# A change to a kernel

A Trainium2 kernel in raw Bass for eight cores. Each change is traced through the code before it is run; then its result is given, and at the end why.

## The inputs

From the reference program:

~~~python
kernel_name = 'mk_seq_preln_d1_jaxref_1024_325dd4'
def setup_inputs(seed: int = 0):
    np.random.seed(seed)
    _w = jnp.asarray
    def _L0_attn_setup():
        import jax, jax.numpy as jnp
        import numpy as np
        DIM = 1024
        HEADS = 16
        GROUPS = 4
        DIM_HEAD = 64
        INNER = HEADS * DIM_HEAD
        KV_DIM = 2 * DIM_HEAD * GROUPS
        B, N = (4, 2048)
        EPS = 1e-06
        def _layernorm(x, scale, bias, eps=EPS):
            mu = jnp.mean(x, axis=-1, keepdims=True)
            var = jnp.mean(jnp.square(x - mu), axis=-1, keepdims=True)
            return (x - mu) * jax.lax.rsqrt(var + eps) * scale + bias
        key = jax.random.key(seed)
        ks = jax.random.split(key, 10)
        lecun = lambda k, shape: jax.random.normal(k, shape, jnp.float32) * (1.0 / np.sqrt(shape[0]))
        return {'x': jax.random.normal(ks[0], (B, N, DIM), jnp.float32), 'ln_scale': jnp.ones((DIM,), jnp.float32), 'ln_bias': jnp.zeros((DIM,), jnp.float32), 'Wq': lecun(ks[1], (DIM, INNER)), 'Wkv': lecun(ks[2], (DIM, KV_DIM)), 'qn_scale': jnp.ones((DIM_HEAD,), jnp.float32), 'qn_bias': jnp.zeros((DIM_HEAD,), jnp.float32), 'kn_scale': jnp.ones((DIM_HEAD,), jnp.float32), 'kn_bias': jnp.zeros((DIM_HEAD,), jnp.float32), 'Wout': lecun(ks[3], (INNER, DIM))}
    _L0_attn_in = _L0_attn_setup()
    def _L0_ffn_setup():
        import jax, jax.numpy as jnp
        import numpy as np
        EMBED_DIM = 1024
        HIDDEN = 4 * EMBED_DIM
        BATCH, SEQ = (4, 4096)
        EPS = 1e-05
        def _quant_weight(w):
            s = jnp.clip(jnp.mean(jnp.abs(w)), EPS, None)
            wq = jnp.clip(jnp.round(w / s), -1.0, 1.0) * s
            return w + jax.lax.stop_gradient(wq - w)
        def _quant_act(x):
            scale = 127.0 / jnp.clip(jnp.max(jnp.abs(x), axis=-1, keepdims=True), EPS, None)
            xq = jnp.clip(jnp.round(x * scale), -128.0, 127.0) / scale
            return x + jax.lax.stop_gradient(xq - x)
        def _bitlinear(x, w):
            return jnp.einsum('bsi,oi->bso', _quant_act(x), _quant_weight(w))
        key = jax.random.key(seed)
        k1, k2, k3 = jax.random.split(key, 3)
        x = jax.random.normal(k1, (BATCH, SEQ, EMBED_DIM), dtype=jnp.float32)
        w1 = jax.random.normal(k2, (HIDDEN, EMBED_DIM), dtype=jnp.float32) * (1.0 / np.sqrt(EMBED_DIM))
        w2 = jax.random.normal(k3, (EMBED_DIM, HIDDEN), dtype=jnp.float32) * (1.0 / np.sqrt(HIDDEN))
        return {'x': x, 'w1': w1, 'w2': w2}
    _L0_ffn_in = _L0_ffn_setup()
    _d = {
        "L0_attn_x": _L0_attn_in["x"],
        "L0_attn_ln_scale": _L0_attn_in["ln_scale"],
        "L0_attn_ln_bias": _L0_attn_in["ln_bias"],
        "L0_attn_Wq": _L0_attn_in["Wq"],
        "L0_attn_Wkv": _L0_attn_in["Wkv"],
        "L0_attn_qn_scale": _L0_attn_in["qn_scale"],
        "L0_attn_qn_bias": _L0_attn_in["qn_bias"],
        "L0_attn_kn_scale": _L0_attn_in["kn_scale"],
        "L0_attn_kn_bias": _L0_attn_in["kn_bias"],
        "L0_attn_Wout": _L0_attn_in["Wout"],
        "L0_ffn_w1": _L0_ffn_in["w1"],
        "L0_ffn_w2": _L0_ffn_in["w2"],
    }
    _x0 = _d["L0_attn_x"]
    _d["L0_attn_x"] = jax.random.normal(jax.random.fold_in(jax.random.key(seed), 1), (16, 2048, 1024), dtype=_x0.dtype)
    del _x0
    return _d
~~~

## The kernel

This version passes the check below. Parts that the changes do not touch are left out, as marked.

~~~python
import numpy as np
import ml_dtypes
from contextlib import ExitStack
import concourse.bass as bass
import concourse.mybir as mybir
from concourse.bass_utils import run_bass_kernel_spmd
from concourse.alu_op_type import AluOpType as OP
F32 = mybir.dt.float32
BF16 = mybir.dt.bfloat16
F16 = mybir.dt.float16
F8 = mybir.dt.float8e4
I32 = mybir.dt.int32
AF = mybir.ActivationFunctionType
AX = mybir.AxisListType
NSEQ, N, D, NH, NG, DH, HID = 2, 2048, 1024, 16, 4, 64, 4096
NT = NSEQ * N // 128
NB = NSEQ * N // 512
RND = 1536.0
SPLIT = 1.9375 / 0.5
SIGN_AND_TWO = -0x3F3F3F40
TABLES = "natural_log_exp_and_others"
SLOTS = {"SG": 6, "LK": 8, "LX": 4, "LAO": 2, "OUT": 4, "SPL": 4, "HTD": 2}
DMA = ("CONST", "SG", "SH", "LK", "LX", "LAO", "AOS", "OUT", "SPL", "LXT", "WRO", "WRQ", "WQS", "WOS", "YTD", "HTD")
TILES = {1: (0, 3), 2: (3, 7), 3: (7, 11), 4: (11, 15), 5: (15, 19), 6: (19, 23), 7: (23, 27), 8: (27, 32)}
STAGE = {2: 4, 3: 8, 4: 12, 5: 16, 6: 20}
SH_SLOT = (0, 1, 2, 3, 0, 1, 2, 4, 0, 1, 4, 0, 4, 0, 4, 0)
PROLOGUE_BANKS = tuple(range(6))
STEADY_BANKS = (0, 1)
TAIL_BANKS = tuple(range(8))
DIRECT = 27
PE_JOBS = ("XT", "KV", "KT", "Q", "QT", "WO", "F1", "F2", "WS")
SHARED = ("XN", "XTE", "KVE", "QE", "WA")
STARTUP = {
    "pe": """
        XT0.0 XT0.1 XT0.2 XT0.3 KV0 KV+0 KV1 KV+1 KV2 KV3 KV+2 KV+3 XT1.0 XT1.1 XT1.2 XT1.3 Q0.0 Q0.1 Q+0.0
        Q1.0 Q+0.1 Q1.1 Q+1.0 Q+1.1 XT2.0 XT2.1 XT2.2 KV4 XT2.3 KV+4 KV5 KT0 KV+5 KV6 Q2.0 KV+6 Q2.1 Q+2.0
        KV7 Q+2.1 Q3.0 KV+7 Q+3.0 Q3.1 QT0 Q+3.1 XT3.0 XT3.1 QT1 XT3.2 XT3.3 QT2 KV8 KV+8 KV9 KT1 KV10 KV+9
        KV11 KV+10 QT3 KV+11 S S S PV S PV KV12 S KV+12 KV13 S KV+13 KV14 S KV15 KV+14 PV KV+15 KT2 S PV
        XT4.0 PV PV S PV S PV XT4.1 XT4.2 S PV XT4.3 KT3 S PV KV16 KV+16 S PV S PV XT5.0 KV17 S PV XT5.1
        KV+17 S PV S PV XT5.2 S PV XT5.3 S KV18 PV S PV KV+18 KV19 S PV S PV KV+19 S PV S PV XT6.0 XT6.1 S PV
        XT6.2 XT6.3 S PV S PV S PV S PV S PV S PV S PV S PV S PV KV20 S PV S PV KV21 S PV S PV KV+20 S PV S
# ... lines 42 to 62 left out
    "dve": """
        BN0 BN1 BN2 BN3 BND0 NM0 WKC0 BNE0 WKC1 BN4 XTE0.3 BN5 BN6 WQM0 BN7 WQM1 NM1 WQM2 XN5 WQM3 BN8 XTE1.3
        BN9 KRD0 BN10 KRD1 BN11 KRD2 BN12 NM2 KRD3 BN13 XN10 QE1.1 BN14 QRD0 BN15 KVE4 QN0 QRD1 KRD4 NM3 KRD5
        XN15 KVE6 QN1 QE2.0 KRD6 QE2.1 KTE0 QE3.0 QRD2 QTE0 KRD7 QN2 QTE1 XTE3.2 QRD3 QTE2 KVE8 QN3 KRD8 KTE1
        BN16 KRD9 BN17 QTE3 KRD10 BN18 KRD11 BN19 BN20 NM4 BN21 KVE12 BN22 XN18 KRD12 BN23 KRD13 KVE15 KRD14
        KTE2 KRD15 BN24 NM5 BN25 XTE4.2 BN26 KTE3 XN23 XN20 BN27 KRD16 WA1.0 XTE5.1 NM6 KVE17 WA1.1 NRM0 XN25
        XN27 KRD17 KVE18 WA1.5 BN28 KRD18 BN29 XTE6.1 BN30 XTE6.3 BN31 KRD19 WA1.2 NM7 WA1.7 XN30 WA1.4 NRM1
        WA1.3 WA1.6 KVE20 KRD20 WA1.8 KRD21 KVE22 WA1.11 KRD22 WA1.10 KRD23 KTE4 NRM2 WA1.13 XTE7.3 WA1.12
        WA1.9 WA0.1 KVE24 KRD24 KVE25 WA0.2 KRD25 WA1.14 KRD26 WA0.3 NRM3 KTE5 KRD27 WA0.0 WA1.15 WA0.8 KRD28
        WA0.4 KRD29 WA0.5 KTE6 KVE30 WA0.7 NRM4 KRD30 KVE31 WA0.6 KRD31 WA0.9 WSE1 QE4.0 WA0.12 QE4.1 WA0.11
        QRD4 NRM5 QE5.0 QE5.1 QN4 KTE7 QRD5 WA0.14 QN5 QE6.0 WA0.15 QE6.1 WA0.10 QRD6 WA0.13 QE7.0 QE7.1 NRM6
        QN6 QRD7 QTE4 WSE0 QN7 QTE5 WT0.0 QTE6 WT0.1 QTE7
    """,
    "pool": """
        ONES0 XN2 XN1 XN3 KSQ0 KSQ1 WQC0 WQC1 WQC2 WQC3 KSQ2 KSQ3 XN11 QSQ0 KN0 KN1 KN2 KN3 QSQ1 KSQ4 KSQ5
        XN12 XN14 KSQ6 XN13 QSQ2 KSQ7 QSQ3 KN4 KN5 KN6 KN7 KSQ8 KSQ9 KSQ10 KSQ11 KN8 KN9 KN10 KN11 XN16 XN17
        KSQ12 XN19 KSQ13 KSQ14 KSQ15 KN12 KN13 KN14 KN15 XN21 XN22 KSQ16 KSQ17 XN24 XN26 KSQ18 KSQ19 XN28
        XN31 XN29 KN16 KN17 KN18 KN19 KSQ20 KSQ21 KSQ22 KSQ23 KN20 KN21 KN22 KN23 KSQ24 KSQ25 KSQ26 KSQ27
        KN24 KN25 KN26 KN27 KSQ28 KSQ29 KSQ30 KSQ31 KN28 KN29 KN30 KN31 QSQ4 QSQ5 QSQ6 QSQ7
    """,
    "sp": """
        LK0 LK1 LK2 LK3 CONST0 SG0 SG1 LK4 LK5 LK6 LK7 SG2 SG3 SG4 SG5 LK8 LK9 LK10 LK11 LK12 LK13 LK14 LK15
        SPL1 SG6 SG7 SG8 SPL2 SG9 LK16 LK17 LK18 LK19 LK20 LK21 LK22 LK23 SPL3 WOS0 WQS0 LK24 LK25 LK26 LK27
        SG11 SG10 SPL4 SG14 SG15 SG12 LK28 LK29 LK30 LK31 SPL5 SG17 SPL6 SG13 SG16 SH7 SG18 SG21 SG20 SG23
        SG22 SG19 SG27 SPL7 SG28 SG24 SG29 SG26 SG25 SG34 SG30 SG31 SG33 SG32 SG35 LXT1 SH0 SG38 SG37 SG40
        SG36 SG39 SG41 SG48 SG49
    """,
}
def chunk(j):
    return 10 + j if j < 6 else j - 6
class Plan:
    def __init__(self):
        self.order = {e: [] for e in ("pe", "act", "dve", "pool", "sp")}
        self.count = {}
        self.value = {}
        self.bank = {}
        self.before = {}
        self.held = {}
        self.banks = PROLOGUE_BANKS
        self.first = {}
        self.turn = 0
        self.due = []
        self.now = 0
    def put(self, engine, kind, *ix):
        name = kind + (str(ix[-1] % SLOTS[kind]) if kind in SLOTS else
                       str(SH_SLOT[ix[-1]]) if kind == "SH" else "_" + engine if kind in SHARED else "")
        self.count[name] = self.count.get(name, 0) + 1
        self.value[(kind, *ix)] = (name, self.count[name] * (16 if kind in DMA else 1))
        self.order[engine].append((kind, *ix))
        if kind in PE_JOBS:
            k = self.banks[self.turn % len(self.banks)]
            self.turn += 1
            self.bank[(kind, *ix)] = k
            self.before[(kind, *ix)] = self.held.get(k)
            self.held[k] = (kind, *ix)
    def at(self, delay, engine, kind, *ix):
        self.due.append((self.now + delay, engine, kind, *ix))
    def flush(self, until=None):
        left = []
        for k, (when, *job) in enumerate(self.due):
            if until is not None and tuple(until) in self.value:
                left = left + self.due[k:]
                break
            if when <= self.now or until is not None:
                self.put(*job)
            else:
                left.append((when, *job))
        self.due = left
    def need(self, *job):
        if job not in self.value:
            self.flush(until=job)
        assert job in self.value, job
def make_plan():
    pl = Plan()
    put, at = pl.put, pl.at
    def tick():
        pl.now += 1
        pl.flush()
    def gap(cost):
        return (cost, list)
    def q(T, h, k=None):
# ... lines 144 to 146 left out
            put("pe", "Q", T, h)
        if k == 0:
            return
        pl.order["pe"].append(("Q+", T, h))
        put("dve", "QE", T, h)
        if h == 1:
            put("pool", "QSQ", T)
            at(2, "dve", "QRD", T)
            at(3, "act", "RQ", T)
            at(4, "dve", "QN", T)
    def qt(T):
        pl.need("QN", T)
        put("pe", "QT", T)
        put("dve", "QTE", T)
    def lao(T):
        put("sp", "LAO", T)
    def wo(T, h, k):
        if k == 0:
            pl.need("LX", T)
            if T and h == 0:
                pl.need("YQ", T - 1)
            put("pe", "WO", T, h)
            return
        pl.order["pe"].append(("WO+", T, h))
        put("dve", "WOE", T, h)
        if h == 1:
            put("dve", "MV3", T)
            put("dve", "AM3", T)
            at(2, "act", "R3", T)
            at(3, "dve", "YQ", T)
    def ytd(T):
        pl.need("YQ", T)
        put("sp", "YTD", T)
    def f1(T, n, k):
        if k == 0:
            if T and n == 0:
                pl.need("HQ", T - 1, 1)
            put("pe", "F1", T, n)
            return
# ... lines 186 to 200 left out
    def htd(T, h):
        pl.need("HQ", T, h)
        put("sp", "HTD", T, h)
    def htd2(T):
        return [(0.0, htd, T, 0), (0.0, htd, T, 1)]
    def f2(T, h, k):
        if k == 0:
            put("pe", "F2", T, h)
        else:
            pl.order["pe"].append(("F2+", T, h, k))
        if k == 7:
            put("dve", "F2E", T, h)
            if h == 1:
                put("sp", "OUT", T)
                if T + 4 < NT:
                    at(1, "sp", "LX", T + 4)
    def F1(T):
        return [(1.0, f1, T, n, k) for n in range(8) for k in (0, 1)]
    def F2(T):
        return [(1.0, f2, T, h, k) for h in (0, 1) for k in range(8)]
    def Q(T):
        return [(1.0, q, T, h, k) for h in (0, 1) for k in (0, 1)]
    def WO(T):
        return [(1.0, wo, T, h, k) for h in (0, 1) for k in (0, 1)]
# ... lines 225 to 240 left out
    REFILL = [(0, r) for r in range(2, 16)] + [(1, r) for r in range(16)]
# ... lines 242 to 253 left out
            at(3, "sp", "LX", 2)
            at(3, "sp", "LX", 3)
    for engine in pl.order:
        startup(engine)
    stream = 0
    for p in range(1, NB + 1):
        jobs = []
        A = 4 * (p + 1)
        if p == 1:
            put("sp", "LXT", 2)
            jobs += [gap(4.5)] + Q(8) + Q(9) + Q(10) + [(0.6, qt, 8)] + Q(11) + [(0.6, qt, 9)]
            jobs += [(0.0, put, "sp", "WRO", 1), (0.0, put, "sp", "LX", 0), (0.0, put, "sp", "LX", 1)]
            jobs += [gap(3.0), (0.6, qt, 10), gap(4.0), (0.0, lao, 0), (0.0, lao, 1), (0.6, qt, 11), gap(3.0)]
            jobs += WO(0) + [gap(1.0)] + WO(1) + [gap(2.5), (0.0, ytd, 0), gap(2.0)] + F1(0) + [(0.0, ytd, 1), (0.0, lao, 2)]
            jobs += [gap(1.0)] + F1(1) + [gap(2.0)] + WO(2) + htd2(0)
            jobs += [(0.0, lao, 3), gap(4.0)] + F2(0)[:8] + [(0.0, ytd, 2)] + F2(0)[8:] + htd2(1)
            jobs += WO(3) + F1(2) + F2(1)[:8] + [(0.0, ytd, 3)] + F2(1)[8:] + htd2(2)
        elif p < NB:
            for T in range(*TILES[p]):
                new = T == TILES[p][0]
# ... lines 274 to 355 left out
    def __init__(self, q, plan, sems):
        self.q, self.plan, self.sems, self.passed = q, plan, sems, {}
    def wait_ge(self, *job):
        name, value = self.plan.value[job]
        if self.passed.get(name, 0) < value:
            self.q.wait_ge(self.sems[name], value)
            self.passed[name] = value
def build_program(detect_races=True):
# ... lines 364 to 367 left out
    x_in = nc.dram_tensor("x", [NSEQ * N, D], F32, kind="ExternalInput").ap()
    wq_in = nc.dram_tensor("wq", [D, D], F32, kind="ExternalInput").ap()
    wkv_in = nc.dram_tensor("wkv", [D, 512], F32, kind="ExternalInput").ap()
    wout_in = nc.dram_tensor("wout", [D, D], F32, kind="ExternalInput").ap()
    w1t_in = nc.dram_tensor("w1t", [D, HID], F32, kind="ExternalInput").ap()
    w2t_in = nc.dram_tensor("w2t", [HID, D], F32, kind="ExternalInput").ap()
    ln2_in = nc.dram_tensor("ln2", [128, 16], F32, kind="ExternalInput").ap()
    qkn_in = nc.dram_tensor("qkn", [128, 4], F32, kind="ExternalInput").ap()
    qkr_in = nc.dram_tensor("qkr", [128, 256], F32, kind="ExternalInput").ap()
    idb_in = nc.dram_tensor("idb", [128, 128], BF16, kind="ExternalInput").ap()
    ones_in = nc.dram_tensor("ones", [128, 128], F32, kind="ExternalInput").ap()
    y_out = nc.dram_tensor("y", [NSEQ * N, D], F32, kind="ExternalOutput").ap()
    scr_x = nc.dram_tensor("scr_x", [NB, 128, 4096], BF16).ap()
    scr_ao = nc.dram_tensor("scr_ao", [NB, 128, 4096], BF16).ap()
    scr_wq = nc.dram_tensor("scr_wq", [128, 8192], BF16).ap()
    scr_wo = nc.dram_tensor("scr_wo", [128, 8192], BF16).ap()
    def sb(name, width, dt):
        return es.enter_context(nc.sbuf_tensor(name, [128, width], dt))[:]
    W1f = sb("W1", 8 * HID, F8)
    W1 = W1f.rearrange("p (c w) -> p c w", w=HID)
    WOB = W1f.bitcast(BF16)[:, 8192:16384]
    W2f = sb("W2", 32 * D, F8)
    W2 = W2f.rearrange("p (c w) -> p c w", w=D)
    WR = sb("WR", 8192, BF16)
    WRc = WR.rearrange("p (c w) -> p c w", w=D)
    K = sb("K", 2 * 2 * N, BF16).rearrange("p (s g n) -> p s g n", s=2, g=2)
    V = sb("V", 2 * 4 * 16 * 65, BF16).rearrange("p (s g k d) -> p s g k d", s=2, g=4, k=16)
    QB = [sb(f"QB{i}", 4096, BF16) for i in range(2)]
    QBc = [a.rearrange("p (c w) -> p c w", w=512) for a in QB]
    WKV = QBc[1]
    Pf = sb("P", 4 * 1024, BF16)
    P = Pf.rearrange("p (k w) -> p k w", w=1024)
    AOf = sb("AO", 4 * 1024, BF16)
    AO = AOf.rearrange("p (t w) -> p t w", w=1024)
    XS = sb("XS", 2 * 1024, F32).rearrange("p (k w) -> p k w", w=1024)
    XSb = XS.rearrange("p k w -> p (k w)").bitcast(BF16)
    AOT = XSb[:, 2048:4096].rearrange("p (k c w) -> p k c w", k=2, c=8)
    XQ = sb("XQ", 1024, F32)
    X2 = sb("X2", 4 * 1024, F32).rearrange("p (k w) -> p k w", w=1024)
    XC = sb("XC", 1024, F32)
    YB = sb("YB", 1024, F32)
    YQ = YB.bitcast(F16)[:, 0:1024]
    YQB = YB.bitcast(BF16)[:, 0:1024]
    YT = YB.bitcast(BF16)[:, 1024:2048].rearrange("p (c w) -> p c w", w=128)
    KR = YB.rearrange("p (k w) -> p k w", w=256)
    KS = XC.rearrange("p (k w) -> p k w", w=256)
    H = sb("H", HID, F32)
    HQ = sb("HQ", HID, F16)
    XN = HQ.bitcast(BF16).rearrange("p (t w) -> p t w", w=1024)
    HT = sb("HT", HID, BF16)
    HTc = [a.rearrange("p (c w) -> p c w", w=128) for a in (HT, Pf)]
    HQB = HQ.bitcast(BF16)
    XT = [a.rearrange("p (c w) -> p c w", w=512) for a in (QB[0], HT, Pf, HT, XSb, HT, XSb, HT)]
    SG = [W2f.bitcast(F32)[:, 2048 * k:2048 * k + 2048] for k in range(4)] + \
        [H[:, 2048 * k:2048 * k + 2048] for k in range(2)]
    SH = [HT.bitcast(F32), SG[3], SG[2], SG[1], X2[:, 2:4].rearrange("p k w -> p (k w)")]
    XK8 = [X2[:, k] for k in range(4)] + [W1f.bitcast(F32)[:, 1024 * k:1024 * k + 1024] for k in range(4)]
    XK = [XK8[T % (8 if T < 28 else 4)] for T in range(NT)]
    QH = sb("QH", 2 * 1024, BF16).rearrange("p (k w) -> p k w", w=1024)
    KH = XC.bitcast(BF16)[:, 1024:2048].rearrange("p (t w) -> p t w", w=256)
    idb = sb("c_idb", 128, BF16)
    ones = sb("c_ones", 128, F32)
# ... lines 430 to 433 left out
    def col(name, width):
        cols[name] = sb("s_" + name, width, F32)
        return cols[name]
# ... lines 437 to 453 left out
    rq = col("rq", 32)
# ... lines 455 to 461 left out
    PSf = es.enter_context(nc.psum_tensor("PS", [128, 2 * 1024], F32))[:]
    PS = PSf.rearrange("p (k w) -> p k w", w=1024)
    PV = es.enter_context(nc.psum_tensor("PV", [128, 1024], F32))[:]
    PA = es.enter_context(nc.psum_tensor("PA", [128, 1024], F32))[:]
    PVr = PV.rearrange("p (r w) -> p r w", w=512)
    def bank(dt, *job):
        k = pl.bank[job]
        area, k = (PA, k) if k < 2 else (PSf, k - 2) if k < 6 else (PV, k - 6)
        return area[:, 512 * k:512 * k + 512] if dt == F32 else \
            area.bitcast(dt)[:, 1024 * k:1024 * k + 1024]
    CONSUMER = {"S": "EXP", "PV": "NRM", "XT": "XTE", "KV": "KVE", "KT": "KTE", "Q": "QE", "QT": "QTE", "WO": "WOE",
                "F1": "F1E", "F2": "F2E", "WS": "WSE"}
    def consumer(kind, *ix):
        if kind == "F1" and ix[0] >= DIRECT:
            return ("GP", *ix)
        return (CONSUMER[kind], *ix)
    sems = {name: es.enter_context(nc.semaphore("m_" + name)) for name in pl.count}
    vseq = es.enter_context(nc.semaphore("vseq"))
    aseq = es.enter_context(nc.semaphore("aseq"))
    blk = es.enter_context(nc.Block())
    def stages(T):
        return max([2] + [p + 1 for p in STAGE if STAGE[p] + 2 <= T])
    def normed(engine, first, last):
        for T in range(first, last):
            engine.wait_ge("XN", T)
    def turned(engine, b):
        for j in range(4):
            engine.wait_ge("XTE", b, j)
    def emptied(engine, b):
        if b == 3:
            engine.wait_ge("SPL", 1)
            engine.wait_ge("KV", 7)
        elif b == 4:
            engine.wait_ge("QN", 3)
        elif b > 4:
            engine.wait_ge("SPL", b - 2)
            engine.wait_ge("KV", 4 * b - 5)
    def taken(engine, T):
        if T >= 2:
            engine.wait_ge("QN", T - 2)
        if T >= 4:
            engine.wait_ge("SPL", 6)
            engine.wait_ge("KV", 27)
    @blk.sync
    def _(q):
        sp = Queue(q, pl, sems)
        for kind, *ix in pl.order["sp"]:
# ... lines 509 to 512 left out
            elif kind == "SG":
# ... lines 514 to 521 left out
                elif 16 <= i < 42:
                    m, r = 1 - (i - 16) // 16, (i - 16) % 16
                    sp.wait_ge("WA", m, r)
                elif i >= 48:
                    sp.wait_ge("WT", 0, i - 48)
                if i < 2:
                    q.dma_start(out=slot.rearrange("p (c w) -> p c w", w=512),
                                in_=wkv_in[512 * i:512 * i + 512].rearrange("(c p) w -> p c w", p=128)
                                ).then_inc(sems[f"SG{i % 6}"], 16)
                elif i < 26:
                    w_in, r = (wq_in, i - 2) if i < 6 else (wout_in, i - 6) if i < 10 else (w2t_in, i - 10)
                    q.dma_start(out=slot.rearrange("p (c w) -> p c w", w=1024),
                                in_=w_in[256 * r:256 * r + 256].rearrange("(c p) w -> p c w", p=128)
                                ).then_inc(sems[f"SG{i % 6}"], 16)
                else:
                    r = i - 26 if i < 42 else chunk(i - 42)
                    q.dma_start(out=slot, in_=w1t_in[128 * (r // 2):128 * (r // 2) + 128,
                                                     2048 * (r % 2):2048 * (r % 2) + 2048]
                                ).then_inc(sems[f"SG{i % 6}"], 16)
            elif kind == "SH":
                r, = ix
# ... lines 543 to 545 left out
                elif r == 0:
                    sp.wait_ge("SPL", 7)
                    sp.wait_ge("KV", 31)
                elif r < 4:
# ... lines 550 to 555 left out
            elif kind == "LK":
                T, = ix
                if T >= 8:
                    sp.wait_ge("XN", T - (8 if T < 28 else 4))
                q.dma_start(out=XK[T], in_=x_in[128 * T:128 * T + 128]).then_inc(sems[f"LK{T % 8}"], 16)
            elif kind == "LX":
                T, = ix
                if T >= 4:
                    sp.wait_ge("OUT", T - 4)
                else:
                    normed(sp, 28, 32)
                    if T >= 2:
                        sp.wait_ge("WT", 1, 14)
                q.dma_start(out=X2[:, T % 4], in_=x_in[128 * T:128 * T + 128]).then_inc(sems[f"LX{T % 4}"], 16)
            elif kind == "AOS":
                p, = ix
                sp.wait_ge("NRM", 8 * p + 7)
                q.dma_start(out=scr_ao[p], in_=AOf).then_inc(sems["AOS"], 16)
            elif kind == "LAO":
                T, = ix
                sp.wait_ge("AOS", T // 4)
                sp.wait_ge("QN", 4 * stages(T) + 3)
                if T >= 2:
                    sp.wait_ge("WO", T - 2, 1)
                q.dma_start_transpose(out=AOT[:, T % 2], in_=scr_ao[T // 4, :, 1024 * (T % 4):1024 * (T % 4) + 1024]
                                      ).then_inc(sems[f"LAO{T % 2}"], 16)
            elif kind == "YTD":
                T, = ix
                sp.wait_ge("YQ", T)
                if T >= 1:
                    sp.wait_ge("F1", T - 1, 7)
                q.dma_start_transpose(out=YT, in_=YQB).then_inc(sems["YTD"], 16)
            elif kind == "HTD":
# ... lines 589 to 598 left out
                q.dma_start_transpose(out=HTc[T >= DIRECT and T % 2][:, 16 * h:16 * h + 16],
                                      in_=HQB[:, 2048 * h:2048 * h + 2048]).then_inc(sems[f"HTD{h}"], 16)
            elif kind == "SPL":
                b, = ix
                turned(sp, b)
                q.dma_start(out=scr_x[b], in_=(None, HT, Pf, HT, XSb, HT, XSb, HT)[b]).then_inc(sems[f"SPL{b % 4}"], 16)
            elif kind == "LXT":
                b, = ix
                sp.wait_ge("SPL", b)
                if b == 1:
                    sp.wait_ge("KV", 31)
                else:
                    sp.wait_ge("S", 128 * (b - 1) - 1)
                q.dma_start(out=QB[b % 2], in_=scr_x[b]).then_inc(sems["LXT"], 16)
            elif kind == "WQS":
                sp.wait_ge("WQC", 3)
                q.dma_start(out=scr_wq, in_=WR).then_inc(sems["WQS"], 16)
            elif kind == "WOS":
                sp.wait_ge("WOC", 3)
                q.dma_start(out=scr_wo, in_=WOB).then_inc(sems["WOS"], 16)
            elif kind == "WRO":
                p, = ix
                sp.wait_ge("WOS", 0)
# ... lines 622 to 628 left out
            elif kind == "OUT":
                T, = ix
                sp.wait_ge("F2E", T, 1)
                q.dma_start(out=y_out[128 * T:128 * T + 128], in_=X2[:, T % 4]).then_inc(sems[f"OUT{T % 4}"], 16)
        for T in range(NT - 4, NT):
            sp.wait_ge("OUT", T)
    @blk.tensor
    def _(q):
        pe = Queue(q, pl, sems)
        def free(kind, *ix):
            was = pl.before[(kind, *ix)]
            if was is not None:
                pe.wait_ge(*consumer(*was))
        q.wait_ge(sems["CONST"], 80)
        for kind, *ix in pl.order["pe"]:
# ... lines 644 to 659 left out
                ins.then_inc(sems["S"], 1)
            elif kind == "PV":
# ... lines 662 to 665 left out
                pe.wait_ge("EXP", i)
                pe.wait_ge("KVE", 16 * s + kt)
                pe.wait_ge("ONES", 0)
                if kt == 0 and u:
# ... lines 670 to 677 left out
            elif kind == "XT":
# ... lines 679 to 682 left out
                for c in (0, 1):
                    for t in range(4):
                        ins = q.transpose(out=o[:, 512 * c + 128 * t:512 * c + 128 * t + 128],
                                          in_=XN[:, t, 256 * j + 128 * c:256 * j + 128 * c + 128], identity=idb)
                ins.then_inc(sems["XT"], 1)
            elif kind in ("KV", "KV+"):
                T, = ix
# ... lines 690 to 712 left out
            elif kind in ("Q", "Q+"):
# ... lines 714 to 716 left out
                if first:
                    free("Q", T, h)
                    if p == 0:
                        turned(pe, 0)
                    else:
                        pe.wait_ge("LXT", p)
                    if p < 3:
                        pe.wait_ge("WQC", 3)
                    else:
                        pe.wait_ge("WRQ", p - 1)
                o = bank(F32, "Q", T, h)
                for c in range(4) if first else range(4, 8):
                    ins = q.matmul(out=o, lhsT=QBc[p % 2][:, c, 128 * t:128 * t + 128],
                                   rhs=WRc[:, c, 512 * h:512 * h + 512], start=(c == 0), stop=(c == 7))
                if not first:
                    ins.then_inc(sems["Q"], 1)
            elif kind == "QT":
                T, = ix
                free("QT", T)
                pe.wait_ge("QN", T)
                o = bank(BF16, "QT", T)
                for c in range(8):
                    ins = q.transpose(out=o[:, 128 * c:128 * c + 128], in_=QH[:, T % 2, 128 * c:128 * c + 128],
                                      identity=idb)
                ins.then_inc(sems["QT"], 1)
            elif kind in ("WO", "WO+"):
                T, h = ix
                first = kind == "WO"
                if first:
                    free("WO", T, h)
                    pe.wait_ge("LAO", T)
                    pe.wait_ge("WRO", stages(T) - 1)
                o = bank(F32, "WO", T, h)
# ... lines 750 to 767 left out
            elif kind in ("F2", "F2+"):
                T, h, k = (*ix, 0) if kind == "F2" else ix
                if k == 0:
                    free("F2", T, h)
                    pe.wait_ge("HTD", T, 0)
                    pe.wait_ge("WT", 1, 15)
                if k == 4:
                    pe.wait_ge("HTD", T, 1)
                o = bank(F32, "F2", T, h)
                for c in range(4 * k, 4 * k + 4):
# ... lines 778 to 781 left out
            elif kind == "WS":
                m, = ix
                free("WS", m)
                for r in range(16):
                    pe.wait_ge("WA", m, r)
                o = bank(F32, "WS", m)
                q.matmul(out=o[:, 0:16], lhsT=ones, rhs=wsum[:, 16 * m:16 * m + 16],
                         start=True, stop=True).then_inc(sems["WS"], 1)
    @blk.scalar
    def _(q):
        act = Queue(q, pl, sems)
        seq = [0]
        def then(ins):
            ins.then_inc(aseq, 1)
            seq[0] += 1
            q.wait_ge(aseq, seq[0])
        table = [None]
        def use(name):
            if table[0] != name:
                q.preload_act_table_set(name)
                table[0] = name
        use(TABLES)
        act.wait_ge("ONES", 0)
        for kind, *ix in pl.order["act"]:
            if kind == "EXP":
# ... lines 807 to 810 left out
                act.wait_ge("BNE", 0)
                act.wait_ge("SPL", 2)
                act.wait_ge("KV", 11)
                q.activation(out=P[:, i % 4], in_=PS[:, i % 2], func=AF.Exp, bias=nbnd[:, 0:1],
                             scale=0.125).then_inc(sems["EXP"], 1)
            elif kind == "GEL":
                T, h = ix
                if h == 0:
                    use("gelu_and_others")
                    act.wait_ge("F1E", T, 7)
                half = H[:, 2048 * h:2048 * h + 2048]
                q.activation(out=half, in_=half, func=AF.Gelu).then_inc(sems["GEL"], 1)
                if h == 1:
                    use(TABLES)
            elif kind == "GP":
                T, n = ix
                use("gelu_and_others")
                act.wait_ge("F1", T, n)
                act.wait_ge("YQ", T)
                act.wait_ge("HQ", T - 1, n // 4)
                q.activation(out=H[:, 512 * n:512 * n + 512], in_=bank(F32, "F1", T, n), func=AF.Gelu,
# ... lines 832 to 844 left out
            elif kind == "XN":
                T, = ix
                b, t = divmod(T, 4)
                act.wait_ge("NM", b)
                if b:
                    act.wait_ge("XT", b - 1, 3)
                q.activation(out=XN[:, t], in_=XK[T], func=AF.Identity, bias=nmx[:, T:T + 1],
                             scale=rx[:, T:T + 1]).then_inc(sems["XN_act"], 1)
            elif kind == "XTE":
                b, j = ix
                act.wait_ge("XT", b, j)
                emptied(act, b)
                o = bank(BF16, "XT", b, j)
# ... lines 858 to 863 left out
            elif kind == "KVE":
                T, = ix
# ... lines 866 to 887 left out
            elif kind == "RQ":
                T, = ix
                act.wait_ge("QRD", T)
                o = rq[:, 16 * (T % 2):16 * (T % 2) + 16]
                then(q.activation(out=o, in_=ssq[:, 16 * (T % 2):16 * (T % 2) + 16], func=AF.Ln,
                                  bias=cst[:, 1:2], scale=1.0 / 64))
                q.activation(out=o, in_=o, func=AF.Exp, scale=-0.5).then_inc(sems["RQ"], 1)
            elif kind == "R3":
                T, = ix
# ... lines 897 to 899 left out
                then(q.activation(out=o, in_=mv3[:, 2 * T + 1:2 * T + 2], func=AF.Ln, bias=cst[:, 2:3]))
                q.activation(out=o, in_=o, func=AF.Exp, scale=-0.5).then_inc(sems["R3"], 1)
            elif kind == "WOC":
                i, = ix
                act.wait_ge("SG", 6 + i)
                q.activation(out=WOB[:, 2048 * i:2048 * i + 2048], in_=SG[i],
                             func=AF.Copy).then_inc(sems["WOC"], 1)
            elif kind == "WA":
                m, r = ix
                act.wait_ge("SG", 26 - 16 * m + r)
                act.wait_ge("ONES", 0)
                w = SG[(26 - 16 * m + r) % 6]
# ... lines 912 to 914 left out
    def _(q):
        pool = Queue(q, pl, sems)
        for kind, *ix in pl.order["pool"]:
            if kind == "ONES":
                q.memset(wsum, 0.0)
                for k, v in enumerate((1e-11, 1e-6, 1e-5)):
                    q.memset(cst[:, k:k + 1], v)
                q.memset(V.rearrange("p s g k d -> p (s g k) d")[:, :, 64:65], 1.0).then_inc(sems["ONES"], 1)
            elif kind == "WQC":
                i, = ix
                pool.wait_ge("WQM", i)
                q.tensor_tensor(out=WR[:, 2048 * i:2048 * i + 2048].rearrange("p (g d) -> p g d", d=64),
                                in0=SG[2 + i].rearrange("p (g d) -> p g d", d=64),
                                in1=gmean[:, 32 * i:32 * i + 32].unsqueeze(2).broadcast_to([128, 32, 64]),
                                op=OP.subtract).then_inc(sems["WQC"], 1)
            elif kind == "KSQ":
                T, = ix
                pool.wait_ge("KVE", T)
                if T >= 2:
                    pool.wait_ge("KRD", T - 2)
                q.tensor_tensor(out=KS[:, T % 2], in0=KR[:, T % 4], in1=KR[:, T % 4],
                                op=OP.mult).then_inc(sems["KSQ"], 1)
            elif kind == "KN":
                T, = ix
                b, t = divmod(T, 4)
                pool.wait_ge("RK", b)
                pool.wait_ge("KVE", T)
                if t == 0 and b:
                    pool.wait_ge("KT", b - 1)
                k = b % 2 * 16 + 4 * t
                q.tensor_tensor(out=KH[:, t].rearrange("p (g d) -> p g d", d=64),
                                in0=KR[:, T % 4].rearrange("p (g d) -> p g d", d=64),
                                in1=rk[:, k:k + 4].unsqueeze(2).broadcast_to([128, 4, 64]),
                                op=OP.mult).then_inc(sems["KN"], 1)
            elif kind == "XN":
                T, = ix
                b, t = divmod(T, 4)
                pool.wait_ge("NM", b)
                if b:
                    pool.wait_ge("XT", b - 1, 3)
                q.tensor_scalar(out=XN[:, t], in0=XK[T], scalar1=rx[:, T:T + 1], scalar2=nmx[:, T:T + 1],
                                op0=OP.mult, op1=OP.add).then_inc(sems["XN_pool"], 1)
            elif kind == "QSQ":
                T, = ix
                for h in (0, 1):
                    pool.wait_ge("QE", T, h)
                if T >= 1:
                    pool.wait_ge("QRD", T - 1)
                q.tensor_tensor(out=XQ, in0=XS[:, T % 2], in1=XS[:, T % 2],
                                op=OP.mult).then_inc(sems["QSQ"], 1)
    @blk.vector
    def _(q):
        dve = Queue(q, pl, sems)
        seq = [0]
        def then(ins):
            ins.then_inc(vseq, 1)
            seq[0] += 1
            q.wait_ge(vseq, seq[0])
        for kind, *ix in pl.order["dve"]:
            if kind == "NRM":
# ... lines 975 to 1011 left out
            elif kind == "BN":
                T, = ix
                dve.wait_ge("LK", T)
                if T >= 2:
                    dve.wait_ge("BN", T - 2)
# ... lines 1017 to 1026 left out
            elif kind == "XN":
                T, = ix
# ... lines 1029 to 1031 left out
                if b:
                    dve.wait_ge("XT", b - 1, 3)
                q.tensor_scalar(out=XN[:, t], in0=XK[T], scalar1=mvx[:, 2 * T:2 * T + 1],
                                scalar2=rx[:, T:T + 1], op0=OP.subtract, op1=OP.mult).then_inc(sems["XN_dve"], 1)
            elif kind == "XTE":
                b, j = ix
                dve.wait_ge("XT", b, j)
                emptied(dve, b)
                o = bank(BF16, "XT", b, j)
# ... lines 1041 to 1046 left out
            elif kind == "KVE":
                T, = ix
# ... lines 1049 to 1056 left out
            elif kind == "KRD":
                T, = ix
# ... lines 1059 to 1077 left out
                              in_=bank(F32, "Q", T, h)).then_inc(sems["QE_dve"], 1)
            elif kind == "QRD":
                T, = ix
# ... lines 1081 to 1083 left out
                                axis=AX.X, op=OP.add).then_inc(sems["QRD"], 1)
            elif kind == "QN":
                T, = ix
                dve.wait_ge("RQ", T)
                if T >= 2:
                    dve.wait_ge("QT", T - 2)
                q.tensor_tensor(out=QH[:, T % 2].rearrange("p (g d) -> p g d", d=64),
                                in0=XS[:, T % 2].rearrange("p (g d) -> p g d", d=64),
                                in1=rq[:, 16 * (T % 2):16 * (T % 2) + 16].unsqueeze(2).broadcast_to([128, 16, 64]),
                                op=OP.mult).then_inc(sems["QN"], 1)
            elif kind == "QTE":
                T, = ix
                p, t = divmod(T, 4)
                dve.wait_ge("QT", T)
                if p == 0 and t == 0:
                    dve.wait_ge("KV", 3)
                q.tensor_scalar(out=QBc[p % 2][:, :, 128 * t:128 * t + 128],
                                in0=bank(BF16, "QT", T).rearrange("p (c w) -> p c w", w=128),
                                scalar1=qkn[:, 0:1], scalar2=qkn[:, 1:2], op0=OP.mult,
                                op1=OP.add).then_inc(sems["QTE"], 1)
            elif kind == "WOE":
                T, h = ix
                dve.wait_ge("WO", T, h)
                dve.wait_ge("LX", T)
                q.tensor_tensor(out=X2[:, T % 4, 512 * h:512 * h + 512], in0=bank(F32, "WO", T, h),
                                in1=X2[:, T % 4, 512 * h:512 * h + 512], op=OP.add).then_inc(sems["WOE"], 1)
            elif kind == "MV3":
                T, = ix
                dve.wait_ge("WOE", T, 1)
                if T >= 1:
                    dve.wait_ge("YQ", T - 1)
                q.bn_stats(out=bs3[:, 0:6], in_=X2[:, T % 4, 0:512])
                then(q.bn_stats(out=bs3[:, 6:12], in_=X2[:, T % 4, 512:1024]))
                q.bn_aggr(out=mv3[:, 2 * T:2 * T + 2], in_=bs3).then_inc(sems["MV3"], 1)
            elif kind == "AM3":
                T, = ix
# ... lines 1120 to 1124 left out
            elif kind == "YQ":
                T, = ix
                dve.wait_ge("R3", T)
                dve.wait_ge("AM3", T)
                dve.wait_ge("WSE", 0)
# ... lines 1130 to 1139 left out
                then(q.tensor_scalar(out=YQ, in0=XC, scalar1=tmp[:, 2:3], scalar2=RND, op0=OP.mult, op1=OP.add))
                q.tensor_scalar(out=YQB, in0=YQ, scalar1=-RND, scalar2=None, op0=OP.add).then_inc(sems["YQ"], 1)
            elif kind == "F1E":
                T, n = ix
                dve.wait_ge("F1", T, n)
                dve.wait_ge("YQ", T)
                if T >= 1:
                    dve.wait_ge("HQ", T - 1, n // 4)
                dve.wait_ge("WT", 0, 11)
                q.tensor_scalar(out=H[:, 512 * n:512 * n + 512], in0=bank(F32, "F1", T, n), scalar1=c1[:, T:T + 1],
                                scalar2=None, op0=OP.mult).then_inc(sems["F1E"], 1)
            elif kind == "HX":
                T, n = ix
# ... lines 1153 to 1162 left out
            elif kind == "HQ":
# ... lines 1164 to 1171 left out
                        dve.wait_ge("HM", T, 1)
                    dve.wait_ge("WSE", 1)
                    then(q.tensor_scalar(out=a, in0=a, scalar1=tmp[:, 5:6], scalar2=1e-5, op0=OP.max, op1=OP.max))
                    q.tensor_scalar(out=c2[:, T:T + 1], in0=a, scalar1=wred[:, 18:19], scalar2=None, op0=OP.mult)
                    then(q.reciprocal(out=tmp[:, 6:7], in_=a))
                    then(q.tensor_scalar(out=tmp[:, 7:8], in0=tmp[:, 6:7], scalar1=127.0, scalar2=None, op0=OP.mult))
                if T >= 1:
                    dve.wait_ge("HTD", T - 1, h)
                else:
                    dve.wait_ge("XT", 7, 3)
                then(q.tensor_scalar(out=HQ[:, 2048 * h:2048 * h + 2048], in0=H[:, 2048 * h:2048 * h + 2048],
                                     scalar1=tmp[:, 7:8], scalar2=RND, op0=OP.mult, op1=OP.add))
                q.tensor_scalar(out=HQB[:, 2048 * h:2048 * h + 2048], in0=HQ[:, 2048 * h:2048 * h + 2048],
                                scalar1=-RND, scalar2=None, op0=OP.add).then_inc(sems["HQ"], 1)
            elif kind == "F2E":
                T, h = ix
                dve.wait_ge("F2", T, h)
                dve.wait_ge("HQ", T, 0)
                q.scalar_tensor_tensor(out=X2[:, T % 4, 512 * h:512 * h + 512], in0=bank(F32, "F2", T, h),
                                       scalar=c2[:, T:T + 1], in1=X2[:, T % 4, 512 * h:512 * h + 512],
                                       op0=OP.mult, op1=OP.add).then_inc(sems["F2E"], 1)
            elif kind == "WKC":
                i, = ix
                dve.wait_ge("SG", i)
                if i:
                    dve.wait_ge("WKC", i - 1)
# ... lines 1198 to 1210 left out
            elif kind == "WQM":
                i, = ix
                dve.wait_ge("SG", 2 + i)
                m = gmean[:, 32 * i:32 * i + 32]
                then(q.tensor_reduce(out=m, in_=SG[2 + i].rearrange("p (g d) -> p g d", d=64), axis=AX.X, op=OP.add))
# ... lines 1216 to 1227 left out
            elif kind == "WA":
                m, r = ix
                dve.wait_ge("SG", 26 - 16 * m + r)
                dve.wait_ge("ONES", 0)
                q.tensor_reduce(out=wsum[:, 16 * m + r:16 * m + r + 1], in_=SG[(26 - 16 * m + r) % 6], axis=AX.X,
                                op=OP.add, apply_absolute_value=True).then_inc(sems["WA_dve"], 1)
            elif kind == "WT":
                m, r = ix
                dve.wait_ge("WSE", m)
                if m == 0:
                    if r >= 6:
                        dve.wait_ge("SG", 42 + r)
                    dve.wait_ge("WOS", 0)
                    normed(dve, 12, 24)
# ... lines 1242 to 1256 left out
def head_order():
    out = []
    for c in range(8):
        a = c if c < 4 else c + 4
        out += list(range(64 * a, 64 * a + 64)) + list(range(64 * a + 256, 64 * a + 320))
    return np.array(out)
def make_inmaps(L):
# ... lines 1264 to 1267 left out
    shared = dict(
# ... lines 1269 to 1276 left out
        qkn=np.ascontiguousarray(np.stack([np.tile(a, 2) for a in norms], axis=1)),
        qkr=np.ascontiguousarray(np.tile(np.concatenate(norms)[None], (128, 1))),
# ... lines 1279 to 1287 left out
def kernel(**inputs):
    nc = build_program()
    maps = make_inmaps(inputs)
    res = run_bass_kernel_spmd(nc, maps, core_ids=list(range(8)))
    out = np.empty((16, N, D), dtype=np.float32)
    for core in range(8):
        out[2 * core:2 * core + 2] = res.results[core]["y"].reshape(NSEQ, N, D)
    return out
~~~

## The check

Each version is built for the chip and then run in the instruction-level simulator with its race detector on. The run must end, and the outputs must be finite and agree with the reference within bounds. A version can fail by a data race, a semaphore race, a deadlock, NaN or inf, wrong values, a read of memory that it has not written, or a refusal by the build. The simulator fills memory that was never written with NaN and refuses most reads of bytes that still belong to an earlier tile. The race detector takes semaphore waits and drains, with what follows from them, as order. Queue order serves between TensorE's matmuls and transposes, except in the row-tile case below; on another engine it does not order a compute instruction's write after an earlier compute instruction's read, whatever the distance. It also counts as data races, when nothing orders them, two engines on one PSUM bank and 32-partition quadrant, reads included; two matmuls from different row tiles of one tiling mode into one bank and quadrant; and two Pool instructions in which different Q7 cores both read or both write the same 16 partitions, the cores being counted from each operand's start partition. A wait on an engine's compute instruction covers its earlier compute instructions. Most reads of SBUF or PSUM bytes last written under another tensor's name are refused, padding included.

## Change 1, to the kernel above

~~~diff
--- before.py
+++ after.py
@@ -29,7 +29,7 @@
 TAIL_BANKS = tuple(range(8))
 DIRECT = 27
 PE_JOBS = ("XT", "KV", "KT", "Q", "QT", "WO", "F1", "F2", "WS")
-SHARED = ("XN", "XTE", "KVE", "QE", "WA")
+SHARED = ("XN", "XTE", "KVE", "QE", "QN", "WA")
 STARTUP = {
     "pe": """
         XT0.0 XT0.1 XT0.2 XT0.3 KV0 KV+0 KV1 KV+1 KV2 KV3 KV+2 KV+3 XT1.0 XT1.1 XT1.2 XT1.3 Q0.0 Q0.1 Q+0.0
@@ -70,22 +70,22 @@
         WA1.3 WA1.6 KVE20 KRD20 WA1.8 KRD21 KVE22 WA1.11 KRD22 WA1.10 KRD23 KTE4 NRM2 WA1.13 XTE7.3 WA1.12
         WA1.9 WA0.1 KVE24 KRD24 KVE25 WA0.2 KRD25 WA1.14 KRD26 WA0.3 NRM3 KTE5 KRD27 WA0.0 WA1.15 WA0.8 KRD28
         WA0.4 KRD29 WA0.5 KTE6 KVE30 WA0.7 NRM4 KRD30 KVE31 WA0.6 KRD31 WA0.9 WSE1 QE4.0 WA0.12 QE4.1 WA0.11
-        QRD4 NRM5 QE5.0 QE5.1 QN4 KTE7 QRD5 WA0.14 QN5 QE6.0 WA0.15 QE6.1 WA0.10 QRD6 WA0.13 QE7.0 QE7.1 NRM6
-        QN6 QRD7 QTE4 WSE0 QN7 QTE5 WT0.0 QTE6 WT0.1 QTE7
+        QRD4 NRM5 QE5.0 QE5.1 KTE7 QRD5 WA0.14 QE6.0 WA0.15 QE6.1 WA0.10 QRD6 WA0.13 QE7.0 QE7.1 NRM6
+        QRD7 QTE4 WSE0 QTE5 WT0.0 QTE6 WT0.1 QTE7
     """,
     "pool": """
         ONES0 XN2 XN1 XN3 KSQ0 KSQ1 WQC0 WQC1 WQC2 WQC3 KSQ2 KSQ3 XN11 QSQ0 KN0 KN1 KN2 KN3 QSQ1 KSQ4 KSQ5
         XN12 XN14 KSQ6 XN13 QSQ2 KSQ7 QSQ3 KN4 KN5 KN6 KN7 KSQ8 KSQ9 KSQ10 KSQ11 KN8 KN9 KN10 KN11 XN16 XN17
         KSQ12 XN19 KSQ13 KSQ14 KSQ15 KN12 KN13 KN14 KN15 XN21 XN22 KSQ16 KSQ17 XN24 XN26 KSQ18 KSQ19 XN28
         XN31 XN29 KN16 KN17 KN18 KN19 KSQ20 KSQ21 KSQ22 KSQ23 KN20 KN21 KN22 KN23 KSQ24 KSQ25 KSQ26 KSQ27
-        KN24 KN25 KN26 KN27 KSQ28 KSQ29 KSQ30 KSQ31 KN28 KN29 KN30 KN31 QSQ4 QSQ5 QSQ6 QSQ7
+        KN24 KN25 KN26 KN27 KSQ28 KSQ29 KSQ30 KSQ31 KN28 KN29 KN30 KN31 QSQ4 QSQ5 QN4 QSQ6 QN5 QSQ7 QN6 QN7
     """,
     "sp": """
         LK0 LK1 LK2 LK3 CONST0 SG0 SG1 LK4 LK5 LK6 LK7 SG2 SG3 SG4 SG5 LK8 LK9 LK10 LK11 LK12 LK13 LK14 LK15
         SPL1 SG6 SG7 SG8 SPL2 SG9 LK16 LK17 LK18 LK19 LK20 LK21 LK22 LK23 SPL3 WOS0 WQS0 LK24 LK25 LK26 LK27
         SG11 SG10 SPL4 SG14 SG15 SG12 LK28 LK29 LK30 LK31 SPL5 SG17 SPL6 SG13 SG16 SH7 SG18 SG21 SG20 SG23
         SG22 SG19 SG27 SPL7 SG28 SG24 SG29 SG26 SG25 SG34 SG30 SG31 SG33 SG32 SG35 LXT1 SH0 SG38 SG37 SG40
-        SG36 SG39 SG41 SG48 SG49
+        SG36 SG39 SG41 LXT2 SG48 SG49
     """,
 }
 def chunk(j):
@@ -153,7 +153,7 @@
             put("pool", "QSQ", T)
             at(2, "dve", "QRD", T)
             at(3, "act", "RQ", T)
-            at(4, "dve", "QN", T)
+            at(4, "pool" if T < 12 else "dve", "QN", T)
     def qt(T):
         pl.need("QN", T)
         put("pe", "QT", T)
@@ -172,8 +172,8 @@
         if h == 1:
             put("dve", "MV3", T)
             put("dve", "AM3", T)
-            at(2, "act", "R3", T)
-            at(3, "dve", "YQ", T)
+            at(2 + (T < 32), "act", "R3", T)
+            at(3 + (T < 32), "dve", "YQ", T)
     def ytd(T):
         pl.need("YQ", T)
         put("sp", "YTD", T)
@@ -260,8 +260,7 @@
         jobs = []
         A = 4 * (p + 1)
         if p == 1:
-            put("sp", "LXT", 2)
-            jobs += [gap(4.5)] + Q(8) + Q(9) + Q(10) + [(0.6, qt, 8)] + Q(11) + [(0.6, qt, 9)]
+            jobs += [gap(0.5)] + Q(8) + Q(9) + Q(10) + [(0.6, qt, 8)] + Q(11) + [(0.6, qt, 9)]
             jobs += [(0.0, put, "sp", "WRO", 1), (0.0, put, "sp", "LX", 0), (0.0, put, "sp", "LX", 1)]
             jobs += [gap(3.0), (0.6, qt, 10), gap(4.0), (0.0, lao, 0), (0.0, lao, 1), (0.6, qt, 11), gap(3.0)]
             jobs += WO(0) + [gap(1.0)] + WO(1) + [gap(2.5), (0.0, ytd, 0), gap(2.0)] + F1(0) + [(0.0, ytd, 1), (0.0, lao, 2)]
@@ -417,6 +416,7 @@
     HT = sb("HT", HID, BF16)
     HTc = [a.rearrange("p (c w) -> p c w", w=128) for a in (HT, Pf)]
     HQB = HQ.bitcast(BF16)
+    HQt = HQB.rearrange("p (c w) -> p c w", w=512)
     XT = [a.rearrange("p (c w) -> p c w", w=512) for a in (QB[0], HT, Pf, HT, XSb, HT, XSb, HT)]
     SG = [W2f.bitcast(F32)[:, 2048 * k:2048 * k + 2048] for k in range(4)] + \
         [H[:, 2048 * k:2048 * k + 2048] for k in range(2)]
@@ -607,9 +607,11 @@
                 sp.wait_ge("SPL", b)
                 if b == 1:
                     sp.wait_ge("KV", 31)
+                elif b == 2:
+                    sp.wait_ge("XT", 7, 3)
                 else:
                     sp.wait_ge("S", 128 * (b - 1) - 1)
-                q.dma_start(out=QB[b % 2], in_=scr_x[b]).then_inc(sems["LXT"], 16)
+                q.dma_start(out=HQB if b == 2 else QB[b % 2], in_=scr_x[b]).then_inc(sems["LXT"], 16)
             elif kind == "WQS":
                 sp.wait_ge("WQC", 3)
                 q.dma_start(out=scr_wq, in_=WR).then_inc(sems["WQS"], 16)
@@ -725,8 +727,9 @@
                     else:
                         pe.wait_ge("WRQ", p - 1)
                 o = bank(F32, "Q", T, h)
+                turn = HQt if p == 2 else QBc[p % 2]
                 for c in range(4) if first else range(4, 8):
-                    ins = q.matmul(out=o, lhsT=QBc[p % 2][:, c, 128 * t:128 * t + 128],
+                    ins = q.matmul(out=o, lhsT=turn[:, c, 128 * t:128 * t + 128],
                                    rhs=WRc[:, c, 512 * h:512 * h + 512], start=(c == 0), stop=(c == 7))
                 if not first:
                     ins.then_inc(sems["Q"], 1)
@@ -817,7 +820,7 @@
                 T, h = ix
                 if h == 0:
                     use("gelu_and_others")
-                    act.wait_ge("F1E", T, 7)
+                act.wait_ge("F1E", T, 4 * h + 3)
                 half = H[:, 2048 * h:2048 * h + 2048]
                 q.activation(out=half, in_=half, func=AF.Gelu).then_inc(sems["GEL"], 1)
                 if h == 1:
@@ -962,6 +965,15 @@
                     pool.wait_ge("QRD", T - 1)
                 q.tensor_tensor(out=XQ, in0=XS[:, T % 2], in1=XS[:, T % 2],
                                 op=OP.mult).then_inc(sems["QSQ"], 1)
+            elif kind == "QN":
+                T, = ix
+                pool.wait_ge("RQ", T)
+                if T >= 2:
+                    pool.wait_ge("QT", T - 2)
+                q.tensor_tensor(out=QH[:, T % 2].rearrange("p (g d) -> p g d", d=64),
+                                in0=XS[:, T % 2].rearrange("p (g d) -> p g d", d=64),
+                                in1=rq[:, 16 * (T % 2):16 * (T % 2) + 16].unsqueeze(2).broadcast_to([128, 16, 64]),
+                                op=OP.mult).then_inc(sems["QN_pool"], 1)
     @blk.vector
     def _(q):
         dve = Queue(q, pl, sems)
@@ -1090,13 +1102,15 @@
                 q.tensor_tensor(out=QH[:, T % 2].rearrange("p (g d) -> p g d", d=64),
                                 in0=XS[:, T % 2].rearrange("p (g d) -> p g d", d=64),
                                 in1=rq[:, 16 * (T % 2):16 * (T % 2) + 16].unsqueeze(2).broadcast_to([128, 16, 64]),
-                                op=OP.mult).then_inc(sems["QN"], 1)
+                                op=OP.mult).then_inc(sems["QN_dve"], 1)
             elif kind == "QTE":
                 T, = ix
                 p, t = divmod(T, 4)
                 dve.wait_ge("QT", T)
                 if p == 0 and t == 0:
                     dve.wait_ge("KV", 3)
+                elif p == 2 and t == 0:
+                    dve.wait_ge("S", 127)
                 q.tensor_scalar(out=QBc[p % 2][:, :, 128 * t:128 * t + 128],
                                 in0=bank(BF16, "QT", T).rearrange("p (c w) -> p c w", w=128),
                                 scalar1=qkn[:, 0:1], scalar2=qkn[:, 1:2], op0=OP.mult,
@@ -1178,7 +1192,7 @@
                 if T >= 1:
                     dve.wait_ge("HTD", T - 1, h)
                 else:
-                    dve.wait_ge("XT", 7, 3)
+                    dve.wait_ge("Q", 11, 1)
                 then(q.tensor_scalar(out=HQ[:, 2048 * h:2048 * h + 2048], in0=H[:, 2048 * h:2048 * h + 2048],
                                      scalar1=tmp[:, 7:8], scalar2=RND, op0=OP.mult, op1=OP.add))
                 q.tensor_scalar(out=HQB[:, 2048 * h:2048 * h + 2048], in0=HQ[:, 2048 * h:2048 * h + 2048],
~~~

### Trace

1. The hunks in order.
 - `SHARED` gains "QN", so its semaphores become `QN_dve` and `QN_pool`.
 - Startup: QN4 to QN7 move from the dve list to the pool list. LXT2 enters the sp list between SG41 and SG48.
 - `q()`: QN goes to pool for T < 12, else dve.
 - `wo()`: R3 and YQ are put one tick later.
 - p == 1: `put("sp", "LXT", 2)` is removed and the gap is 0.5 instead of 4.5.
 - New view `HQt` of HQB, [128, 8, 512].
 - LXT 2 waits on XT(7,3) and writes HQB.
 - Q for p == 2 reads `HQt`.
 - GEL waits on F1E(T, 4h+3).
 - Pool gets a QN branch; the dve one increments `QN_dve`.
 - QTE 8 waits on S 127.
 - HQ at T = 0 waits on Q(11,1).

2. QN names. `put` names a shared kind by engine and `wait_ge` looks the job up, so QT, `taken` and LAO get the right semaphore. Startup QN0 to QN3 stay on dve: `QN_dve` 1 to 4. QN4 to QN7 are `QN_pool` 1 to 4, QN8 to QN11 are 5 to 8, and QN12 is `QN_dve` 5. `emptied` at b == 4 asks for QN 3, still dve. LAO 0 asks for QN 11, `QN_pool` 8. The increments in both branches name the matching semaphores.

3. Does RQ T overwrite `rq` slot T%2 while pool's QN T-2 reads it? DVE order no longer supplies that. For T = 6: QE6 goes through `taken`, which asks for QN 4. QSQ6 waits on QE6. Pool also has QN4 ahead of QSQ6. The wait inside QRD is left out, but QRD needs XQ from QSQ, and RQ waits on QRD. QN4, QE6, QSQ6, QRD6, RQ6 form a chain. XS[0] is covered by the same `taken` wait. QH[0] is covered by `pool.wait_ge("QT", T - 2)`. At the crossing, QE12 asks for QN 10 on pool and QE14 for QN 12 on dve; both resolve.

4. Can pool lock up? The list is QSQ5 QN4 QSQ6 QN5 QSQ7 QN6 QN7. QN4 needs RQ4, from QRD4, which dve has before QE5.0. QSQ6 needs QE6, which needs QN4, already ahead. QN5 needs QRD5, ahead of QE6.0. QSQ7 needs QE7, which needs QN5, ahead. QN6 needs QT4, which needs only QN4 and a bank; QN7 needs QRD7, and dve reaches it without QN6. In p == 1, QN8 is due 4 ticks after QSQ8 and QSQ10 comes about 8 jobs later. No cycle shows; the act and PE startup tails are left out. The new operands are SBUF only and legal for Pool, all starting at partition 0, so each core keeps its own partitions.

5. New home of the LXT 2 data. HQ is 4096 F16, so HQB is [128, 4096] BF16, matching `scr_x[2]`. The old contents are XN, last read by the transposes of XT(7,3), and LXT 2 waits on that. Later writes are HQ 0, now behind Q(11,1), which is the last reader since TensorE completes matmuls in order. `scr_x[2]` is guarded by `sp.wait_ge("SPL", b)`. The bytes are sound.

6. QB[0]. QTE 8 is now its first writer for p == 2. S of p == 0 are numbers 0 to 127, and the wait on S 127 stands before QTE 8; QTE 9 to 11 sit behind it in the DVE queue. LXT 4 still waits on S 383. This closes.

7. GEL h = 0 covers H[:, 0:2048], written by F1E n = 0..3, and waits on n = 3; h = 1 waits on n = 7. R3 and YQ shift together, with R3 still before YQ, and `need("YQ", ...)` flushes them. Nothing printed breaks.

8. The semaphore of LXT. "LXT" is not in `SLOTS`, so one semaphore serves all: LXT 1 has value 16 and LXT 2 has 32. Each DMA adds 16. PE's Q(4,0) runs `pe.wait_ge("LXT", p)` with p = 1, hence LXT ≥ 16. Is LXT 1 complete before LXT 2 is issued? Formerly LXT 2 waited on S 127, the last score job of stage 0. Whether PE has Q(4,0) before it lies in left-out lines, but that was the wait going through PE. Now the wait is XT(7,3), and XTE7.3 stands far earlier on dve than KVE31, whereas LXT 1 itself waits on KV 31. The new wait says nothing about LXT 1.

9. Do the jobs between them help? sp has LXT1 SH0 SG38 SG37 SG40 SG36 SG39 SG41 LXT2. SH0 waits on SPL 7 and KV 31. SG36 to SG41 wait on WA(0, i-32): SG41 on WA(0,9), SG38 on WA(0,6), and so on. The dve list reads `WA0.6 KRD31 WA0.9 WSE1 QE4.0`. WA(0,9) reads SG35 and stands before QE4.0, the first dve job needing Q4, so it does not show that LXT 1 landed. SPL 2 is a store to DRAM made long before. No printed wait on this path follows from LXT 1's data.

10. So both DMAs can be in flight on one semaphore. The Trainium skill (DMA: Bandwidth & Descriptors) says that completion is not FIFO per issuing engine, and that with two DMAs in flight sharing a semaphore the later one's early increments can fill the count. Q(4,0)'s wait for 16 can be met by a mix of the two loads' early increments while `QB[1]` is still being written. Issue order on sp does not repair it. Elsewhere the reuse is serialised: LX T+4 waits on OUT, `emptied` waits on SPL b-2 before a slot repeats, and YTD waits on F1(T-1,7).

11. Could Q(4,0) already have passed before LXT 2 goes out? Only timing could do that. PE must finish LXT 1's wait first, and nothing on sp waits for a PE job behind Q(4,0). A detector working from waits finds no order between the wait and LXT 2's increment.

12. Weighing. The QN move, the HQB reuse and the QB[0] guard all close. The shared "LXT" semaphore does not: a wait for 16 faces two unordered increments of 16. The accompanying possible early read of QB[1] follows from the same fault, and the semaphore race is the form expected first. Residual doubt is the unseen PE and act startup order.

Verdict before the run: it fails with a semaphore race (chance of passing: 13 in 100).

### Result

The version failed with a semaphore race.

~~~text
SemaphoreRace: SP (I-210) increments semaphore 166:m_LXT from 16 to 32 and is not ordered after PE (I-2515)'s wait for it >= 16, which can be met by SP (I-197) (incremented it to 16) and also by this update: on hardware the wait may pass after either.
~~~

## Trying a fix

Steps 8 to 10 found this fault: m_LXT's update from 16 to 32 (I-210) is LXT 2, unordered with PE's LXT 1 wait (I-2515) and with LXT 1 itself (I-197). Separate counts by parity preserve the early LXT 2 load; waiting for Q(4,0) would delay it.

~~~diff
--- before.py
+++ after.py
@@ -20,5 +20,5 @@
 SIGN_AND_TWO = -0x3F3F3F40
 TABLES = "natural_log_exp_and_others"
-SLOTS = {"SG": 6, "LK": 8, "LX": 4, "LAO": 2, "OUT": 4, "SPL": 4, "HTD": 2}
+SLOTS = {"SG": 6, "LK": 8, "LX": 4, "LAO": 2, "OUT": 4, "SPL": 4, "HTD": 2, "LXT": 2}
 DMA = ("CONST", "SG", "SH", "LK", "LX", "LAO", "AOS", "OUT", "SPL", "LXT", "WRO", "WRQ", "WQS", "WOS", "YTD", "HTD")
 TILES = {1: (0, 3), 2: (3, 7), 3: (7, 11), 4: (11, 15), 5: (15, 19), 6: (19, 23), 7: (23, 27), 8: (27, 32)}
@@ -612,5 +612,5 @@
                 else:
                     sp.wait_ge("S", 128 * (b - 1) - 1)
-                q.dma_start(out=HQB if b == 2 else QB[b % 2], in_=scr_x[b]).then_inc(sems["LXT"], 16)
+                q.dma_start(out=HQB if b == 2 else QB[b % 2], in_=scr_x[b]).then_inc(sems[f"LXT{b % 2}"], 16)
             elif kind == "WQS":
                 sp.wait_ge("WQC", 3)
~~~

LXT 1 and LXT 2 now count separately, and `wait_ge` finds each name in the plan. LXT 3 reuses the odd count only after S 255, likely behind PE's Q(4,0) wait; LXT 4 follows S 383 and likely Q(8,0). The patch needs one more semaphore and no SBUF. The remaining risks are a left-out use of the old name and a hazard from the QN move or early HQB load that this message hid. A pass is more likely than not. Chance of passing: 77 in 100.

The patched version passed the check.

The pass confirms that counting by parity cures the fault: each early wait now has one source, and LXT 2 keeps its early issue and gap of 0.5. It costs one semaphore and adds no wait. The placing of LXT 3 and LXT 4 behind PE's waits was marked likely and rests partly on left-out lists. The patched version was not run on a chip.

## Why change 1 failed

The deciding rule is a settled point of the check: where a wait counts a DMA's increments, an increment that it did not count is safe only if it is ordered after that wait, or after the increments that the wait counted. The Trainium skill on DMA gives the reason on hardware, as step 10 says. Before the change, LXT 2 waited on `S` 127, and likely PE passed the LXT 1 wait before that score job; PE's startup tail is left out. A chip could be harmed too: Q(4,0) could read `QB[1]` before its data lands. Not run.

The trace in hindsight. The verdict before the run was right, and steps 8 to 10 decided it.

Step 9's "No printed wait on this path follows from LXT 1's data" agrees with the message. The WA jobs that SG36 to SG41 wait on, WA(0,4) to WA(0,9), all stand in the printed dve list ahead of QE4.0. The print alone does not close the point, because PE's startup tail is left out; the message shows that no ordering held.

Step 4's clean result and step 11's ordering also rest on left-out PE and act lists. The patched version's pass supports steps 2 to 7 in the simulator, including the HQB reuse, the Pool QN and the QTE 8 guard, with the gap of 0.5 as the change set it. No run tested any of those hunks alone.

To carry over. When a DMA load is issued earlier by giving it a different wait, check that the new increment is ordered after every wait on an earlier load's count of the same semaphore, or after the increments which that wait counted; otherwise add a wait that gives one of these orders, or give the two loads separate semaphores.
